# A change to a kernel

A Trainium2 kernel in raw Bass. Each change is traced through the code before it is run; then its result is given, and at the end why.

## The inputs

The reference program's inputs, by name, type and shape:

~~~text
x: float32 [8, 56, 256]
ctx_1024: float32 [8, 1500, 128]
mask_BxS2_bf1: bool [8, 1500]
L0_xattn_Wq: float32 [256, 2048]
L0_xattn_Wk: float32 [128, 2048]
L0_xattn_Wv: float32 [128, 2048]
L0_xattn_Wo: float32 [2048, 256]
L0_xattn_gq: float32 [128]
L0_xattn_gk: float32 [128]
L0_ffn_w_fc: float32 [1024, 256]
L0_ffn_w_proj: float32 [256, 1024]
L1_xattn_Wq: float32 [256, 2048]
L1_xattn_Wk: float32 [128, 1024]
L1_xattn_Wv: float32 [128, 1024]
L1_xattn_Wo: float32 [2048, 256]
L1_ffn_gate_w: float32 [8, 256]
L1_ffn_w_gate: float32 [8, 256, 176]
L1_ffn_w_up: float32 [8, 256, 176]
L1_ffn_w_down: float32 [8, 176, 256]
L1_ffn_sw_gate: float32 [256, 352]
L1_ffn_sw_up: float32 [256, 352]
L1_ffn_sw_down: float32 [352, 256]
~~~

## The kernel

This version passes the check below. Parts that the changes do not touch are left out, as marked.

~~~python
import math
from contextlib import ExitStack
import concourse.bass as bass
from concourse import mybir
ALU = mybir.AluOpType
ACT = mybir.ActivationFunctionType
AX = mybir.AxisListType
F32 = mybir.dt.float32
F16 = mybir.dt.float16
U8 = mybir.dt.uint8
B, SQ, DM = 8, 56, 256
SK, CD = 1500, 128
H, HD = 16, 128
KV1 = 8
KP, KT = 125, 12
NT, TP = 4, 112
TOK = NT * TP
KK = DM // 128
HU = 8
QU = HU * SQ
QJ = QU // TP
NU = B * H // HU
SW = KT * QU
FF = 4 * DM
FO = FF // 128
E, EI = 8, 176
IT = 88
NHT = E * EI // IT
NST = 2 * EI // IT
EXPG = 3
NC = KT // EXPG
CH = EXPG * QU
NSC = 2
SHIFT = 11 * math.log(2.0)
NEG = -1.0e30
def wait(eng, sem, value):
    if isinstance(value, int) and value <= 0:
        return
    eng.wait_ge(sem, value)
def build(nc, x, ctx, mask, Wq0, Wk0, Wv0, Wo0, gq, gk, w_fc, w_proj,
          Wq1, Wk1, Wv1, Wo1, gate_w, w_gate, w_up, w_down, sw_gate, sw_up, sw_down, out):
    with ExitStack() as st:
        def sb(name, shape, dt=F32):
            return st.enter_context(nc.sbuf_tensor(name, shape, dt))
        def ps(name, shape, dt=F32):
            return st.enter_context(nc.psum_tensor(name, shape, dt))
        def sem(name):
            return st.enter_context(nc.semaphore(name))
        ctx_flat = sb("ctx16", [128, B * 2 * KT * CD], F16)[:, :]
        ctx16 = ctx_flat.rearrange("p (b l t c) -> p b l t c", b=B, l=2, t=KT)
        ctxT_flat = sb("ctxT", [128, 2 * B * KT * KP], F16)[:, :]
        ctxT = ctxT_flat.rearrange("p (l b t n) -> p l b t n", l=2, b=B, t=KT)
        S_flat = sb("S", [128, 2 * SW])[:, :]
        S = S_flat.rearrange("p (r n) -> p r n", r=2)
        qk_flat = sb("qk", [128, B * 2 * 2 * QU], F16)[:, :]
        qk = qk_flat.rearrange("p (g b l n) -> p b g l n", b=B, g=2, l=2)
        acT = qk_flat.bitcast(F32).rearrange("p (g b n) -> p b g n", b=B, g=2)
# ... lines 58 to 60 left out
        xn_flat = sb("xn", [128, NT * DM])[:, :]
        xn = xn_flat[0:TP].rearrange("p (j d) -> p j d", j=NT)
        xnT = sb("xnT", [128, KK, TOK])
        ident = sb("ident", [128, 128])
        ident16 = sb("ident16", [128, 128], F16)
        ones = sb("ones", [128, 128])
        ones16 = sb("ones16", [128, 128], F16)
        macc = sb("macc", [KP, QU])
        msp = sb("msp", [KP, QU])
        mcol = sb("mcol", [TP, QJ])
        dacc = xn_flat[0:KP, 0:QU]
        rden = xn_flat[:, QU:2 * QU]
        ssq, krstd, ktmp = [t.rearrange("p (t h) -> p t h", t=KT) for t in (
            xnT[0:KP, :, :].rearrange("p k n -> p (k n)")[:, CH // 2:CH // 2 + KT * HU],
            xnT[0:KP, :, :].rearrange("p k n -> p (k n)")[:, CH // 2 + KT * HU:CH // 2 + 2 * KT * HU],
            wbuf[0:KP, SW + CH // 2:SW + CH // 2 + KT * HU])]
        mask_u8 = sb("mask_u8", [KP, B, KT], U8)
        mask_f = sb("mask_f", [KP, B, KT])
        half_bias = sb("half_bias", [KP, B + 3, KT])
        shift = sb("shift", [128, 1])
        mbias = sb("mbias", [KP, 3, KT])
# ... lines 82 to 97 left out
        p_hi = [wbuf[0:KP, SW:SW + CH // 2].bitcast(F16).rearrange("p (t n) -> p t n", t=EXPG),
                xnT[0:KP, :, :].rearrange("p k n -> p (k n)")[:, 0:CH // 2].bitcast(F16)
                .rearrange("p (t n) -> p t n", t=EXPG)]
        def chunk(slot, c):
            return slots[slot][0:KP, c * CH:(c + 1) * CH].rearrange("p (t n) -> p t n", t=EXPG)
        def p_lo(slot, c):
            return slots[slot][0:KP, c * CH:c * CH + CH // 2].bitcast(F16).rearrange("p (t n) -> p t n", t=EXPG)
        def tiles(slot):
            return slots[slot][0:KP].rearrange("p (t n) -> p t n", t=KT)
        def slot_of(l, u):
            return (0, 2)[u % 2] if l == 0 else u % 3
        wq_sb = S0[:, 0:KK * H * HD].rearrange("p (k n) -> p k n", k=KK)
# ... lines 110 to 158 left out
        pk = ps("pk", [128, 2, 1024])
        praw = ps("praw", [128, 2, 512])
        pA = ps("pA", [128, 512])
        pB = ps("pB", [128, 512])
        pA16 = pA[:, :].bitcast(F16)
        pB16 = pB[:, :].bitcast(F16)
        bank = [pk[:, 0, 0:512], pk[:, 0, 512:1024], pk[:, 1, 0:512], pk[:, 1, 512:1024]]
        PV0, DEN0 = pB[:, 0:QU], pA[:, 0:QU]
        def banks1(g):
            return bank[g][:, 0:QU], bank[2 + g][:, 0:QU]
        def fold_bank(l, n):
            return (praw[:, n % 2, :] if l == 0 or n % 4 < 2 else (pA, pB)[n % 2][:, :])[:, 0:TOK]
        ld_x, ld_g, ld_wk, ld_wq, ld_mask = sem("ld_x"), sem("ld_g"), sem("ld_wk"), sem("ld_wq"), sem("ld_mask")
        ld_ctx = [sem(f"ld_ctx{b}") for b in range(B)]
        ld_wvo = [sem(f"ld_wvo{l}") for l in range(2)]
        ld_wo_hi = [sem(f"ld_wo_hi{l}") for l in range(2)]
        ld_ffn, ld_wq1, ld_wk1, ld_moe, ld_wd = sem("ld_ffn"), sem("ld_wq1"), sem("ld_wk1"), sem("ld_moe"), sem("ld_wd")
        idz, consts, chain, pchain = sem("idz"), sem("consts"), sem("chain"), sem("pchain")
        ln_var, ln_rstd, xn_ready, xnT_ps, xnT_ready = (sem("ln_var"), sem("ln_rstd"), sem("xn_ready"),
# ... lines 178 to 188 left out
        class Attn:
            def __init__(self, l):
# ... lines 191 to 194 left out
                self.mcol = sem(f"mcol{l}")
                self.mbc = sem(f"mbc{l}")
                self.msp = sem(f"msp{l}")
                self.sub = sem(f"sub{l}")
                self.exp = sem(f"exp{l}")
                self.hi = sem(f"hi{l}")
                self.dsum = sem(f"dsum{l}")
                self.lo = sem(f"lo{l}")
                self.pv = sem(f"pv{l}")
                self.rden = sem(f"rden{l}")
                self.ac = sem(f"ac{l}")
                self.oT_ps = sem(f"oT_ps{l}")
                self.oT = sem(f"oT{l}")
                self.y = sem(f"y{l}")
                self.x = sem(f"x{l}")
        at = [Attn(0), Attn(1)]
        wabs, wsum_ps, gam_ready, tern, ternT_ps, ternT = (sem("wabs"), sem("wsum_ps"), sem("gam_ready"),
                                                          sem("tern"), sem("ternT_ps"), sem("ternT"))
        z_ready, zT_ps, zT_hi, zT_lo = sem("z_ready"), sem("zT_ps"), sem("zT_hi"), sem("zT_lo")
# ... lines 214 to 222 left out
        def _(sp):
# ... lines 224 to 233 left out
            for b in range(2, B):
                wait(sp, ctxT_ps, 3 * (b - 1))
                wait(sp, ctx_lo, b - 1)
                sp.dma_start(stage[0:KP, b % 2], cv[:, b]).then_inc(ld_ctx[b], 16)
            wait(sp, k_ps, NU * KT)
            wait(sp, k_red, NU * KT)
            sp.dma_start(wv_sb, Wv0.rearrange("c (h d) -> c h d", h=H)).then_inc(ld_wvo[0], 16)
            wo0_v = Wo0.rearrange("(h d) n -> d h n", h=H)
            sp.dma_start(wo_lo, wo0_v[:, 0:HU, :]).then_inc(ld_wvo[0], 16)
            wait(sp, at[0].pv, NC * (NU - 1))
            sp.dma_start(wo_hi[0], wo0_v[:, HU:H, :]).then_inc(ld_wo_hi[0], 16)
            wait(sp, at[0].pv, NC * NU)
            sp.dma_start(wfc_sb, w_fc.rearrange("(o p) d -> p o d", p=128)).then_inc(ld_ffn, 16)
            sp.dma_start(wpj_sb, w_proj.rearrange("(o p) d -> p o d", p=128)).then_inc(ld_ffn, 16)
# ... lines 248 to 250 left out
            sp.dma_start(wq_sb, Wq1.rearrange("(k p) n -> p k n", p=128)).then_inc(ld_wq1, 16)
            wait(sp, at[1].pv, NC * (NU - 2))
            sp.dma_start(wv_sb[:, 0:KV1, :], Wv1.rearrange("c (h d) -> c h d", h=KV1)).then_inc(ld_wvo[1], 16)
            wo1_v = Wo1.rearrange("(h d) n -> d h n", h=H)
            sp.dma_start(wo_lo, wo1_v[:, 0:HU, :]).then_inc(ld_wvo[1], 16)
            wait(sp, at[1].pv, NC * (NU - 1))
            sp.dma_start(wo_hi[1], wo1_v[:, HU:H, :]).then_inc(ld_wo_hi[1], 16)
            wait(sp, at[1].raw, NU * KT)
            for e in range(E):
                sp.dma_start(wg_sb[:, e], w_gate[e].rearrange("(k p) i -> p k i", p=128)).then_inc(ld_moe, 16)
# ... lines 261 to 263 left out
            sp.dma_start(gw_sb, gate_w).then_inc(ld_moe, 16)
            wait(sp, at[1].pv, NC * NU)
            sp.dma_start(wd_sb[:, 0:NHT, :], w_down.rearrange("e (a p) d -> p (e a) d", p=IT)).then_inc(ld_wd, 16)
            sp.dma_start(wd_sb[:, NHT:NHT + NST, :], sw_down.rearrange("(a p) d -> p a d", p=IT)).then_inc(ld_wd, 16)
# ... lines 268 to 272 left out
        def _(pool):
# ... lines 274 to 281 left out
            pool.memset(ones16[:, :], 1.0).then_inc(consts, 1)
            pool.memset(shift[:, :], SHIFT).then_inc(consts, 1)
            pool.memset(half_bias[:, B:B + 3, :], 0.0).then_inc(consts, 1)
            pool.wait_ge(consts, 7)
            def ln_pow(n):
                pool.wait_ge(ln_var, n + 1)
                pool.tensor_tensor(lnr[:, :], lnv[:, :], mhalf[0:TP, :].broadcast_to([TP, NT]), ALU.pow).then_inc(ln_rstd, 1)
# ... lines 289 to 295 left out
            def subtract0(u, slot, c):
                pool.tensor_tensor(chunk(slot, c), chunk(slot, c),
                                   msp[:, :].unsqueeze(1).broadcast_to([KP, EXPG, QU]),
                                   ALU.subtract).then_inc(at[0].sub, 1)
# ... lines 300 to 313 left out
            def low_halves(l, u, slot, c):
                a = at[l]
                pool.wait_ge(a.hi, NC * u + c + 1)
                if c < NSC:
                    pool.wait_ge(a.dsum, (NSC * EXPG - 1) * u + c * EXPG + EXPG - 1)
                pool.tensor_tensor(p_lo(slot, c), chunk(slot, c), p_hi[c % 2], ALU.subtract).then_inc(a.lo, 1)
            def unit0(u, slot, first):
                pool.wait_ge(at[0].msp, u + 1)
                subtract0(u, slot, 0)
                for c in range(NC):
                    if c + 1 < NC:
                        subtract0(u, slot, c + 1)
                    if c < NSC:
                        sum_weights(0, u, slot, c, first)
                    low_halves(0, u, slot, c)
# ... lines 329 to 335 left out
            def mask_context(b):
                for l in range(2):
                    pool.tensor_tensor(ctx16[0:KP, b, l], ctx16[0:KP, b, l],
                                       mask_f[:, b, :].unsqueeze(2).broadcast_to([KP, KT, CD]),
                                       ALU.mult).then_inc(ctx_masked, 1)
# ... lines 341 to 346 left out
            def mask_bias(b, mb):
                pool.tensor_tensor(mbias[:, mb, :], half_bias[:, b, :], half_bias[:, b, :],
                                   ALU.add).then_inc(mbias_ready, 1)
            def unit1(b, g, mb, slot, first=False):
                u = 2 * b + g
                for c in range(NC):
                    if c < NSC:
                        sum_weights(1, u, slot, c, first)
                    low_halves(1, u, slot, c)
                if g == 1:
                    pool.wait_ge(at[1].score, KT * (u + 1))
                    mask_bias(b + 3, mb)
            for b in range(3):
# ... lines 360 to 362 left out
            with pool.Fori(0, 2) as i:
                for k in range(6):
                    unit1(3 * i + 2 + k // 2, k % 2, (2 + k // 2) % 3, slot_of(1, 4 + k))
            pool.wait_ge(at[1].raw, NU * KT)
            pool.memset(tri, 1.0).then_inc(pchain, 1)
            pool.wait_ge(pchain, 1)
# ... lines 369 to 372 left out
        def _(pe):
            def transpose(out_, in_, idn):
                k = in_.shape[0]
                return pe.transpose(out_, in_, idn[0:k, 0:k])
            def stream_T(n, ready, count):
                wait(pe, ready, count)
                for k in range(KK):
                    for j in range(NT):
                        mm = transpose(bank[2 + k][:, j * TP:(j + 1) * TP], xn[:, j, k * 128:(k + 1) * 128], ident)
                    mm.then_inc(xnT_ps, 1)
# ... lines 383 to 390 left out
            def context_T(b):
                pe.wait_ge(ld_ctx[b], 16)
                for q in range(3):
                    n = 3 * b + q
                    wait(pe, ctxT_lo, n - 1)
                    for i in range(4):
                        mm = transpose(praw[:, n % 2, i * KP:(i + 1) * KP], stage[0:KP, b % 2, 4 * q + i, :], ident)
                    mm.then_inc(ctxT_ps, 1)
            stream_T(0, xn_ready, NT)
            def fold(l, g):
                for i in range(HU):
                    n = l * H + g * HU + i
                    wait(pe, qk_lo, n - (1 if l == 0 else 3))
                    h = g * HU + i
                    w = wkT[0][:, h, :] if l == 0 else wkT[1][:, h // 2, :]
                    if l == 0 and i == 0:
                        pe.wait_ge(ctxT_lo, 12 + 12 * g)
                    pe.matmul(fold_bank(l, n), w, qT[l][:, i, :], start=True, stop=True).then_inc(qk_ps, 1)
            def queries(i):
                g, j = i // NT, i % NT
                wait(pe, qn_ready, i - 1)
                for n in range(2):
                    for k in range(KK):
                        mm = pe.matmul(pk[0:TP, i % 2, n * 512:(n + 1) * 512], xnT[:, k, j * TP:(j + 1) * TP],
                                       wq_sb[:, k, g * 1024 + n * 512:g * 1024 + (n + 1) * 512],
                                       start=(k == 0), stop=(k == KK - 1))
                mm.then_inc(q_ps, 1)
# ... lines 418 to 435 left out
                    mm.then_inc(qT_ps, 1)
                if i == NT - 1:
                    pe.wait_ge(qT_ready, 2 * NT)
                    fold(0, 0)
            def keys(b, g, before=None):
                u = 2 * b + g
                for t in range(KT):
                    if before:
                        before(t)
                    wait(pe, k_sq, u * KT + t - 1)
                    for n in range(2):
                        o = pk[0:KP, t % 2, n * 512:(n + 1) * 512]
                        c0 = g * 1024 + n * 512
                        for i, (lc, lw) in enumerate(((0, 0), (0, 1), (1, 0))):
                            mm = pe.matmul(o, ctxT[:, lc, b, t, :], wk16[:, lw, c0:c0 + 512],
                                           start=(i == 0), stop=(i == 2))
                    mm.then_inc(k_ps, 1)
            def scores(l, b, g, before=None):
                a, u = at[l], 2 * b + g
                for t in range(KT):
                    if before:
                        before(t)
                    wait(pe, a.score, u * KT + t - 1)
                    for i, (lc, lq) in enumerate(((0, 0), (0, 1), (1, 0))):
                        mm = pe.matmul(praw[0:KP, t % 2, 0:QU], ctxT[:, lc, b, t, :], qk[:, b, g, lq, :],
                                       start=(i == 0), stop=(i == 2))
                    mm.then_inc(a.raw, 1)
            def max_T(l, u):
                a = at[l]
                pe.wait_ge(a.mstep, (KT - 1) * (u + 1))
                for j in range(QJ):
                    mm = transpose(pA[0:TP, j * KP:(j + 1) * KP], macc[:, j * TP:(j + 1) * TP], ident)
                mm.then_inc(a.maccT, 1)
            def max_spread(l, u):
                a = at[l]
                pe.wait_ge(a.mcol, u + 1)
                for j in range(QJ):
                    mm = pe.transpose((pA, pB)[l][0:KP, j * TP:(j + 1) * TP], mcol[:, j:j + 1].broadcast_to([TP, KP]),
                                      ident[0:TP, 0:TP])
                mm.then_inc(a.mbc, 1)
            def weights(l, slot, c, den, stop):
                for t in range(EXPG):
                    pe.matmul(den, ones16[0:KP, :], p_hi[c % 2][:, t, :], start=False, stop=False)
                    mm = pe.matmul(den, ones16[0:KP, :], p_lo(slot, c)[:, t, :], start=False,
                                   stop=stop and t == EXPG - 1)
                return mm
            def attend(l, b, g, slot, c, pv, den, last=False):
                a, u = at[l], 2 * b + g
                if c == 0:
                    wait(pe, a.ac, u - l)
                pe.wait_ge(a.hi, NC * u + c + 1)
                for t in range(EXPG):
                    for lc in range(2):
                        pe.matmul(pv, ctx16[0:KP, b, lc, EXPG * c + t, :], p_hi[c % 2][:, t, :],
                                  start=(c == 0 and t == 0 and lc == 0), stop=False)
                pe.wait_ge(a.lo, NC * u + c + 1)
                for t in range(EXPG):
                    mm = pe.matmul(pv, ctx16[0:KP, b, 0, EXPG * c + t, :], p_lo(slot, c)[:, t, :],
                                   start=False, stop=(c == NC - 1 and t == EXPG - 1))
                if c == (NC - 1 if l == 0 else NSC):
                    if l == 0:
                        wait(pe, a.msp, (NU if last else u + 2))
                    pe.wait_ge(a.dsum, (NSC * EXPG - 1) * (u + 1))
                    pe.matmul(den, ones[0:KP, :], dacc, start=True, stop=False)
                if l == 1 and c >= NSC:
                    mm = weights(l, slot, c, den, c == NC - 1)
                if l == 0 and c == NC - 1:
                    for d in range(NSC, NC):
                        mm = weights(l, slot, d, den, d == NC - 1)
                mm.then_inc(a.pv, 1)
            pe.wait_ge(wk_lo, 1)
            pe.wait_ge(qn_ready, 2 * NT)
            keys(0, 0)
            pe.wait_ge(qT_ready, 4 * NT)
            fold(0, 1)
            pe.wait_ge(qk_lo, H)
            pe.wait_ge(ctx_lo, B)
            def step0(b, g, n):
                u = 2 * b + g
                bp, gp = (b, 0) if g == 1 else (b - 1, 1)
                def in_scores(t):
                    if t == 3 and n != 0:
                        max_spread(0, u - 1)
                    if t == 7 and n not in (0, 1):
                        attend(0, b - 1, g, slot_of(0, g), NC - 1, PV0, DEN0)
                def in_keys(t):
                    if t in (4, 9) and n != 0:
                        attend(0, bp, gp, slot_of(0, gp), t // 5, PV0, DEN0)
                scores(0, b, g, in_scores)
                if n != -1:
                    bn, gn = (b, 1) if g == 0 else (b + 1, 0)
                    keys(bn, gn, in_keys)
                else:
                    in_keys(4)
                    in_keys(9)
                if n != 0:
                    attend(0, bp, gp, slot_of(0, gp), 2, PV0, DEN0)
                    if n != 1:
                        pe.wait_ge(at[0].rden, u - 1)
                max_T(0, u)
            for g in range(2):
                step0(0, g, g)
            with pe.Fori(1, B - 1) as b:
                nc.disable_value_cache = True
                for g in range(2):
                    step0(b, g, None)
                nc.disable_value_cache = False
            step0(B - 1, 0, None)
            step0(B - 1, 1, -1)
            max_spread(0, NU - 1)
            attend(0, B - 1, 0, slot_of(0, 0), NC - 1, PV0, DEN0)
            for c in range(NC):
                if c == NC - 1:
                    pe.wait_ge(at[0].rden, NU - 1)
                attend(0, B - 1, 1, slot_of(0, 1), c, PV0, DEN0, last=True)
            def project(l):
                a = at[l]
                pe.wait_ge(a.ac, NU)
                pe.wait_ge(ld_wvo[l], 32)
                for h in range(H + 1):
                    if h < H:
                        wait(pe, a.oT, h - 1)
                        g, i = h // HU, h % HU
                        w = wv_sb[:, h, :] if l == 0 else wv_sb[:, h // 2, :]
                        pe.matmul(praw[:, h % 2, 0:TOK].rearrange("p (b q) -> p b q", b=B), w,
                                  acT[:, :, g, i * SQ:(i + 1) * SQ],
                                  start=True, stop=True).then_inc(a.oT_ps, 1)
                    if h > 0:
                        pe.wait_ge(a.oT, h)
                        if h == HU + 1:
                            pe.wait_ge(ld_wo_hi[l], 16)
                        w = wo_lo[:, h - 1, :] if h <= HU else wo_hi[l][:, h - 1 - HU, :]
                        for j in range(NT):
                            mm = pe.matmul(bank[j][0:TP, 0:DM], oT[l][:, (h - 1) % 2, j * TP:(j + 1) * TP],
                                           w, start=(h == 1), stop=(h == H))
                        if h == H:
                            mm.then_inc(a.y, 1)
                    if l == 0 and h == HU:
                        pe.wait_ge(wabs, 2)
                        pe.matmul(pA[:, 0:2], ones[:, :], wsum[:, :], start=True, stop=True).then_inc(wsum_ps, 1)
            project(0)
            pe.wait_ge(gam_ready, 1)
# ... lines 578 to 639 left out
            def step1(b, g, slot, n):
                u = 2 * b + g
                def in_scores(t):
                    if t == 2 and n >= 1:
                        max_T(1, u - 1)
                    if t == 5 and n >= 1:
                        if n >= 2:
                            pe.wait_ge(at[1].sub, NC * (u - 1))
                        max_spread(1, u - 1)
                    if t > 0 and t % EXPG == 0 and n >= 2:
                        attend(1, b - 1, g, (slot + 1) % 3, t // EXPG - 1, *banks1(g))
                scores(1, b, g, in_scores)
                if n >= 2:
                    attend(1, b - 1, g, (slot + 1) % 3, NC - 1, *banks1(g))
            for u in range(4):
                step1(u // 2, u % 2, slot_of(1, u), u)
            with pe.Fori(0, 2) as i:
                nc.disable_value_cache = True
                for k in range(6):
                    step1(3 * i + 2 + k // 2, k % 2, slot_of(1, 4 + k), 9)
                nc.disable_value_cache = False
            max_T(1, NU - 1)
            for c in range(NC):
                attend(1, B - 1, 0, slot_of(1, NU - 2), c, *banks1(0))
                if c == 0:
                    pe.wait_ge(at[1].sub, NC * (NU - 1))
                    max_spread(1, NU - 1)
            for c in range(NC):
                attend(1, B - 1, 1, slot_of(1, NU - 1), c, *banks1(1))
            project(1)
# ... lines 670 to 706 left out
        def _(act):
            act.wait_ge(ld_wk, 16)
            act.activation(wk16[:, 0, :], wk_sb, ACT.Copy, scale=16.0).then_inc(wk_hi, 1)
            def context_hi(b):
                for q in range(3):
                    n = 3 * b + q
                    act.wait_ge(ctxT_ps, n + 1)
                    act.activation(ctxT[:, 0, b, 4 * q:4 * q + 4, :].rearrange("p t n -> p (t n)"),
                                   praw[:, n % 2, 0:4 * KP], ACT.Copy).then_inc(ctxT_hi, 1)
            def stream_copy(n):
                for k in range(KK):
                    act.wait_ge(xnT_ps, KK * n + k + 1)
                    act.activation(xnT[:, k, :], bank[2 + k][:, 0:TOK], ACT.Copy).then_inc(xnT_ready, 1)
            stream_copy(0)
            def fold_hi(l, g):
                for i in range(HU):
                    n = l * H + g * HU + i
                    act.wait_ge(qk_ps, n + 1)
                    act.activation(qk[:, :, g, 0, i * SQ:(i + 1) * SQ],
                                   fold_bank(l, n).rearrange("p (b q) -> p b q", b=B),
                                   ACT.Copy).then_inc(qk_hi, 1)
# ... lines 728 to 741 left out
                        act.activation(qT[0][:, 4 * n:4 * n + 4, j * TP:(j + 1) * TP],
                                       pt[:, 0:4 * TP].rearrange("p (h t) -> p h t", h=4),
                                       ACT.Copy).then_inc(qT_ready, 1)
                if g == 0:
                    fold_hi(0, 0)
            def square(u, t):
                act.wait_ge(k_ps, u * KT + t + 1)
                wait(act, k_red, u * KT + t - 1)
                act.activation(sq[0:KP, t % 2, :], pk[0:KP, t % 2, :], ACT.Square).then_inc(k_sq, 1)
            def exps(l, u, slot, c, first=False):
                a = at[l]
                act.wait_ge(a.sub, u * NC + c + 1)
                act.activation(chunk(slot, c), chunk(slot, c), ACT.Exp, bias=shift[0:KP, :]).then_inc(a.exp, 1)
                if not first or c > 1:
                    act.wait_ge(a.pv, NC * u + (max(0, c - 1) if l == 0 else c - 1))
                act.wait_ge(a.exp, u * NC + c + 1)
                act.activation(p_hi[c % 2], chunk(slot, c), ACT.Copy).then_inc(a.hi, 1)
            def copy_max(u):
                act.wait_ge(at[0].mbc, u + 1)
                act.activation(msp[:, :], pA[0:KP, 0:QU], ACT.Copy).then_inc(at[0].msp, 1)
            def key_r0(u):
                act.wait_ge(k_var, u + 1)
                act.activation(ktmp[:, :, :], ssq[:, :, :], ACT.Ln).then_inc(k_ln, 1)
                act.wait_ge(k_ln, u + 1)
                act.activation(krstd[:, :, :], ktmp[:, :, :], ACT.Exp, scale=-0.5).then_inc(k_r0, 1)
            act.wait_ge(wkT_ps, 4)
            act.wait_ge(wk_lo, 1)
# ... lines 769 to 773 left out
            def step0(b, g, n):
                u = 2 * b + g
                def exps0(c):
                    if n != 0:
                        exps(0, u - 1, slot_of(0, 1 - g), c, n == 1)
                if n != 0:
                    copy_max(u - 1)
                exps0(0)
                for t in range(KT):
                    if n != -1:
                        square(u + 1, t)
                    if t in (1, 6, 10):
                        exps0((1, 6, 10).index(t) + 1)
                if n != -1:
                    key_r0(u + 1)
            for g in range(2):
                step0(0, g, g)
            with act.Fori(1, B - 1) as b:
                for g in range(2):
                    step0(b, g, None)
            step0(B - 1, 0, None)
            step0(B - 1, 1, -1)
            copy_max(NU - 1)
            for c in range(NC):
                exps(0, NU - 1, slot_of(0, 1), c)
            def project(l):
                a = at[l]
                for h in range(H):
                    act.wait_ge(a.oT_ps, h + 1)
                    act.activation(oT[l][:, h % 2, :], praw[:, h % 2, 0:TOK], ACT.Copy).then_inc(a.oT, 1)
                    if l == 0 and h in (3, 5):
                        i = (h - 3) // 2
                        act.wait_ge(ld_ffn, 32)
                        wait(act, wabs, i)
                        act.activation(wabs_out, (wfc_sb, wpj_sb)[i].rearrange("p o d -> p (o d)"), ACT.Abs,
                                       accum_out=wsum[:, i:i + 1]).then_inc(wabs, 1)
            project(0)
            for k in range(KK):
                act.wait_ge(xnT_ps, KK + k + 1)
                act.activation(zT[:, 0, k, :], bank[2 + k][:, 0:TOK], ACT.Copy).then_inc(zT_hi, 1)
            act.wait_ge(gam_ready, 1)
            for j in range(NT):
                act.wait_ge(h_ps, j + 1)
                act.activation(hbuf[:, j, :], pk[0:TP, j % 2, :], ACT.Gelu, scale=gam[0:TP, 0:1]).then_inc(h_act, 1)
            for o in range(FO):
                act.wait_ge(hT_ps, o + 1)
                act.activation(hT16[:, 0, o, :], praw[:, o % 2, 0:TOK], ACT.Copy).then_inc(hT_hi, 1)
            for k in range(KK):
                act.wait_ge(xnT_ps, 2 * KK + k + 1)
                act.activation(xnT[:, k, :], bank[2 + k][:, 0:TOK], ACT.Copy).then_inc(xnT_ready, 1)
            for g in range(2):
                for i in range(HU):
                    m = g * HU + i
                    act.wait_ge(qT_ps, 16 + m + 1)
                    if g == 1 and i == 0:
                        act.wait_ge(qk_ps, H + HU)
                    act.activation(qT[1][:, i, :], bank[m % 2][:, 0:TOK], ACT.Copy).then_inc(qT_ready, 1)
                fold_hi(1, g)
            def step1(b, g, mb, slot, n):
                a, u = at[1], 2 * b + g
                if g == 0:
                    act.wait_ge(mbias_ready, b + 1)
                for t in range(KT):
                    if n >= 3 and t % EXPG == 0:
                        act.wait_ge(a.pv, NC * (u - 3) + t // EXPG + 1)
                    act.wait_ge(a.raw, u * KT + t + 1)
                    act.activation(tiles(slot)[:, t, :], praw[0:KP, t % 2, 0:QU], ACT.Identity,
                                   bias=mbias[:, mb, t:t + 1], scale=float(HD) ** -0.5).then_inc(a.score, 1)
                    if t % EXPG == EXPG - 1:
                        c = t // EXPG
                        if c < NC - 1 and n >= 2:
                            exps(1, u - 2, (slot + 1) % 3, c + 1, n == 2)
                        if c == NC - 1 and n >= 1:
                            exps(1, u - 1, (slot + 2) % 3, 0, n == 1)
            for u in range(4):
                step1(u // 2, u % 2, u // 2, slot_of(1, u), u)
            with act.Fori(0, 2) as i:
                for k in range(6):
                    step1(3 * i + 2 + k // 2, k % 2, (2 + k // 2) % 3, slot_of(1, 4 + k), 9)
            for c in range(1, NC):
                exps(1, NU - 2, slot_of(1, NU - 2), c)
            for c in range(NC):
                exps(1, NU - 1, slot_of(1, NU - 1), c)
            project(1)
            for k in range(KK):
                act.wait_ge(xnT_ps, 3 * KK + k + 1)
                act.activation(xnT[:, k, :], bank[2 + k][:, 0:TOK], ACT.Copy).then_inc(xnT_ready, 1)
            act.wait_ge(lg_sub, 1)
            act.activation(ex, lg, ACT.Exp).then_inc(lg_exp, 1)
            for n in range(NHT + NST):
                act.wait_ge(gu_ps, n + 1)
                wait(act, moeh, n - 1)
                act.activation(sil[:, n % 2, :], bank[2 * (n % 2)][0:IT, 0:TOK], ACT.Silu).then_inc(silu, 1)
        @block.vector
        def _(dve):
            links = [0]
            def link(ins):
                links[0] += 1
                ins.then_inc(chain, 1)
                dve.wait_ge(chain, links[0])
# ... lines 874 to 891 left out
            dve.wait_ge(ld_g, 32)
            dve.tensor_tensor(g2[:, 2:3], g2[:, 0:1], g2[:, 1:2], ALU.mult).then_inc(g_ready, 1)
            dve.wait_ge(g_ready, 1)
            for q in range(4):
                dve.wait_ge(wkT_ps, q + 1)
                dve.tensor_scalar(wkT[0][:, 4 * q:4 * q + 4, :], bank[q % 2].rearrange("p (h c) -> p h c", h=4),
                                  g2[:, 2:3], None, ALU.mult).then_inc(wkT_ready, 1)
            dve.wait_ge(wk_hi, 1)
            dve.scalar_tensor_tensor(out=wk16[:, 1, :], in0=wk_sb, scalar=16.0, in1=wk16[:, 0, :],
                                     op0=ALU.mult, op1=ALU.subtract).then_inc(wk_lo, 1)
            def context_lo(b):
                for q in range(3):
                    n = 3 * b + q
                    dve.wait_ge(ctxT_hi, n + 1)
                    dve.tensor_tensor(ctxT[:, 1, b, 4 * q:4 * q + 4, :].rearrange("p t n -> p (t n)"),
                                      praw[:, n % 2, 0:4 * KP],
                                      ctxT[:, 0, b, 4 * q:4 * q + 4, :].rearrange("p t n -> p (t n)"),
                                      ALU.subtract).then_inc(ctxT_lo, 1)
            def fold_lo(l, g):
                for i in range(HU):
                    n = l * H + g * HU + i
                    dve.wait_ge(qk_hi, n + 1)
                    dve.tensor_tensor(qk[:, :, g, 1, i * SQ:(i + 1) * SQ],
                                      fold_bank(l, n).rearrange("p (b q) -> p b q", b=B),
                                      qk[:, :, g, 0, i * SQ:(i + 1) * SQ], ALU.subtract).then_inc(qk_lo, 1)
            for g in range(2):
                for j in range(NT):
                    i = g * NT + j
                    dve.wait_ge(q_sq, i + 1)
                    link(dve.tensor_reduce(qss[:, :], qsq.rearrange("p (h d) -> p h d", h=HU), AX.X, ALU.add))
                    dve.tensor_scalar(qvar[:, :], qss[:, :], 1.0 / HD, 1e-5, ALU.mult, ALU.add).then_inc(q_var, 1)
                    context_lo(i)
                    dve.wait_ge(q_rstd, i + 1)
                    wait(dve, qT_ps, 2 * i)
                    dve.tensor_tensor(qn.rearrange("p (h d) -> p h d", h=HU),
                                      pk[0:TP, i % 2, :].rearrange("p (h d) -> p h d", h=HU),
                                      qrstd[:, :].unsqueeze(2).broadcast_to([TP, HU, HD]),
                                      ALU.mult).then_inc(qn_ready, 1)
                if g == 0:
                    fold_lo(0, 0)
# ... lines 932 to 934 left out
            dve.tensor_scalar(half_bias[:, 0:B, :], mask_f[:, :, :], -NEG / 2, NEG / 2, ALU.mult,
                              ALU.add).then_inc(mask_ready, 1)
            def key_sum(u, t):
                dve.wait_ge(k_sq, u * KT + t + 1)
                dve.tensor_reduce(ssq[:, t, :], sq[0:KP, t % 2, :].rearrange("p (h d) -> p h d", h=HU),
                                  AX.X, ALU.add).then_inc(k_red, 1)
            def key_var(u):
                dve.wait_ge(k_red, KT * (u + 1))
                dve.tensor_scalar(ssq[:, :, :], ssq[:, :, :], 1.0 / 256.0, HD * 1e-5, ALU.mult,
                                  ALU.add).then_inc(k_var, 1)
            def max_step(l, u, slot, t):
                a = at[l]
                s = tiles(slot)
                dve.wait_ge(a.score, u * KT + t + 1)
                if t > 1:
                    dve.wait_ge(a.mstep, u * (KT - 1) + t - 1)
                else:
                    wait(dve, a.maccT, u)
                dve.tensor_tensor(macc[:, :], s[:, 0, :] if t == 1 else macc[:, :], s[:, t, :],
                                  ALU.max).then_inc(a.mstep, 1)
            def max_col(l, u):
                a = at[l]
                dve.wait_ge(a.maccT, u + 1)
                dve.tensor_reduce(mcol[:, :], pA[0:TP, 0:QJ * KP].rearrange("p (j s) -> p j s", j=QJ), AX.X,
                                  ALU.max).then_inc(a.mcol, 1)
            def subtract(l, u, slot, c):
                a = at[l]
                if c == 0:
                    dve.wait_ge(a.mbc, u + 1)
                s = chunk(slot, c)
                dve.tensor_tensor(s, s, pB[0:KP, 0:QU].unsqueeze(1).broadcast_to([KP, EXPG, QU]),
                                  ALU.subtract).then_inc(a.sub, 1)
            def finish(l, b, g, pv, den):
                a, u = at[l], 2 * b + g
                dve.wait_ge(a.pv, NC * (u + 1))
                if isinstance(u, int):
                    wait(dve, a.ac, u)
                dve.reciprocal(rden, den).then_inc(a.rden, 1)
                dve.wait_ge(a.rden, u + 1)
                dve.tensor_tensor(acT[:, b, g, :], pv, rden, ALU.mult).then_inc(a.ac, 1)
            def key_newton(u):
                r0, t, v = krstd[:, :, :], ktmp[:, :, :], ssq[:, :, :]
                dve.wait_ge(k_r0, u + 1)
                dve.scalar_tensor_tensor(out=t, in0=r0, scalar=-0.5, in1=r0, op0=ALU.mult,
                                         op1=ALU.mult).then_inc(k_newton, 1)
                dve.wait_ge(k_newton, 2 * u + 1)
                dve.tensor_tensor(t, t, v, ALU.mult).then_inc(k_newton, 1)
                dve.wait_ge(k_newton, 2 * u + 2)
                dve.scalar_tensor_tensor(out=r0, in0=t, scalar=1.5, in1=r0, op0=ALU.add,
                                         op1=ALU.mult).then_inc(k_rstd, 1)
            for t in range(KT):
                key_sum(0, t)
# ... lines 987 to 989 left out
            def step0(b, g, n):
                a, u = at[0], 2 * b + g
                s = tiles(slot_of(0, g)).rearrange("p t (h q) -> p t h q", h=HU)
                dve.wait_ge(k_rstd, u + 1)
                if n == 0:
                    dve.wait_ge(qT_ps, 4 * NT)
                    dve.wait_ge(qk_ps, H)
                for t in range(KT):
                    if n not in (0, 1) and t % EXPG == 0 and t // EXPG < NC - 1:
                        dve.wait_ge(a.pv, NC * (u - 2) + (t // EXPG + 1 if t // EXPG < NSC else NC))
                    dve.wait_ge(a.raw, u * KT + t + 1)
                    dve.tensor_tensor(s[:, t, :, :], praw[0:KP, t % 2, 0:QU].rearrange("p (h q) -> p h q", h=HU),
                                      krstd[:, t, :].unsqueeze(2).broadcast_to([KP, HU, SQ]),
                                      ALU.mult).then_inc(a.score, 1)
                if n not in (0, 1):
                    finish(0, b - 1, g, PV0, DEN0)
                m = 1
                if n != -1:
                    for t in range(KT):
                        key_sum(u + 1, t)
                        if t in (3, 6, 9):
                            max_step(0, u, slot_of(0, g), m)
                            m += 1
                    key_var(u + 1)
                for t in range(m, KT):
                    max_step(0, u, slot_of(0, g), t)
                if n != -1:
                    key_newton(u + 1)
                max_col(0, u)
            for g in range(2):
                step0(0, g, g)
            with dve.Fori(1, B - 1) as b:
                for g in range(2):
                    step0(b, g, None)
            step0(B - 1, 0, None)
            step0(B - 1, 1, -1)
            for g in range(2):
                finish(0, B - 1, g, PV0, DEN0)
            def residual(l):
                dve.wait_ge(at[l].y, 1)
                for j in range(NT):
                    dve.tensor_tensor(x_sb[:, j, :], bank[j][0:TP, 0:DM], x_sb[:, j, :],
                                      ALU.add).then_inc(at[l].x, 1)
                dve.wait_ge(at[l].x, NT)
            dve.wait_ge(wsum_ps, 1)
            inv = 1.0 / float(FF * DM)
            dve.tensor_scalar(gam[:, :], pA[:, 0:2], inv, None, ALU.mult).then_inc(gam_ready, 1)
            dve.wait_ge(gam_ready, 1)
            dve.tensor_scalar(thr[:, 0, :], gam[:, :], 1e-6, 0.5, ALU.add, ALU.mult)
# ... lines 1039 to 1054 left out
            def clip_absmax(src, j, ready):
                dve.tensor_scalar(src[:, j, :], src[:, j, :], amx[:, j:j + 1], namx[:, j:j + 1],
                                  ALU.min, ALU.max).then_inc(ready, 1)
            def absmax(src):
                for j in range(NT):
                    dve.tensor_reduce(amx[:, j:j + 1], src[:, j, :], AX.X, ALU.max)
                    s = dve.tensor_reduce(namx[:, j:j + 1], src[:, j, :], AX.X, ALU.min)
                link(s)
                link(dve.scalar_tensor_tensor(out=namx[:, :], in0=amx[:, :], scalar=-1.0, in1=namx[:, :],
                                              op0=ALU.mult, op1=ALU.min))
                link(dve.tensor_scalar(amx[:, :], namx[:, :], -1.0, None, ALU.mult))
# ... lines 1066 to 1095 left out
            for j in range(NT):
                dve.wait_ge(f_ps, j + 1)
                dve.scalar_tensor_tensor(out=x_sb[:, j, :], in0=bank[j][0:TP, 0:DM], scalar=gam[0:TP, 1:2],
                                         in1=x_sb[:, j, :], op0=ALU.mult, op1=ALU.add).then_inc(f_done, 1)
            dve.wait_ge(f_done, NT)
            for q in range(2):
                dve.wait_ge(wkT_ps, 5 + q)
                dve.tensor_copy(wkT[1][:, 4 * q:4 * q + 4, :],
                                (pA if q == 0 else pB)[:, :].rearrange("p (h c) -> p h c", h=4)).then_inc(wkT_ready, 1)
            normalise(4, x_sb, xn, 1e-5, xn_ready)
            for g in range(2):
                fold_lo(1, g)
            def step1(b, g, slot, n):
                u = 2 * b + g
                if n >= 2:
                    subtract(1, u - 2, (slot + 1) % 3, NC - 1)
                if n >= 1:
                    max_col(1, u - 1)
                for t in range(1, KT):
                    max_step(1, u, slot, t)
                    if t == 2 and n >= 3:
                        bf, gf = (b - 1, 0) if g == 1 else (b - 2, 1)
                        finish(1, bf, gf, *banks1(gf))
                    if t in (4, 7, 10) and n >= 1:
                        subtract(1, u - 1, (slot + 2) % 3, t // EXPG - 1)
# ... lines 1121 to 1171 left out
_INS = ['x', 'ctx_1024', 'mask_BxS2_bf1', 'L0_xattn_Wq', 'L0_xattn_Wk', 'L0_xattn_Wv', 'L0_xattn_Wo',
# ... lines 1173 to 1175 left out
def kernel(**inputs):
# ... lines 1177 to 1182 left out
    for name in _INS:
# ... lines 1184 to 1187 left out
        args.append(nc.dram_tensor(f"in_{name}_dram", a.shape, _mybir.dt.from_np(a.dtype), kind="ExternalInput").ap())
    out = nc.dram_tensor("out_dram", (B, SQ, DM), F32, kind="ExternalOutput").ap()
# ... lines 1190 to 1193 left out
~~~

## The check

Each version is built for the chip and then run in the instruction-level simulator with its race detector on. The run must end, and the outputs must be finite and agree with the reference within bounds. A version can fail by a data race, a semaphore race, a deadlock, NaN or inf, wrong values, a read of memory that it has not written, or a refusal by the build. The simulator fills memory that was never written with NaN and refuses most reads of bytes that still belong to an earlier tile. The race detector takes semaphore waits and drains, with what follows from them, as order. Queue order serves between TensorE's matmuls and transposes, except in the row-tile case below; on another engine it does not order a compute instruction's write after an earlier compute instruction's read, whatever the distance. It also counts as data races, when nothing orders them, two engines on one PSUM bank and 32-partition quadrant, reads included; two matmuls from different row tiles of one tiling mode into one bank and quadrant; and two Pool instructions in which different Q7 cores both read or both write the same 16 partitions, the cores being counted from each operand's start partition. A wait on an engine's compute instruction covers its earlier compute instructions. Most reads of SBUF or PSUM bytes last written under another tensor's name are refused, padding included.

## Change 1, to the kernel above

~~~diff
--- before.py
+++ after.py
@@ -69,7 +69,6 @@
         msp = sb("msp", [KP, QU])
         mcol = sb("mcol", [TP, QJ])
         dacc = xn_flat[0:KP, 0:QU]
-        rden = xn_flat[:, QU:2 * QU]
         ssq, krstd, ktmp = [t.rearrange("p (t h) -> p t h", t=KT) for t in (
             xnT[0:KP, :, :].rearrange("p k n -> p (k n)")[:, CH // 2:CH // 2 + KT * HU],
             xnT[0:KP, :, :].rearrange("p k n -> p (k n)")[:, CH // 2 + KT * HU:CH // 2 + 2 * KT * HU],
@@ -165,7 +164,9 @@
         bank = [pk[:, 0, 0:512], pk[:, 0, 512:1024], pk[:, 1, 0:512], pk[:, 1, 512:1024]]
         PV0, DEN0 = pB[:, 0:QU], pA[:, 0:QU]
         def banks1(g):
-            return bank[g][:, 0:QU], bank[2 + g][:, 0:QU]
+            return bank[g][:, 0:QU], bank[2][:, 0:QU]
+        def raw_bank(l, t):
+            return (praw[:, t % 2, :] if l == 0 else (praw[:, 0, :], praw[:, 1, :], bank[3])[t % 3])[0:KP, 0:QU]
         def fold_bank(l, n):
             return (praw[:, n % 2, :] if l == 0 or n % 4 < 2 else (pA, pB)[n % 2][:, :])[:, 0:TOK]
         ld_x, ld_g, ld_wk, ld_wq, ld_mask = sem("ld_x"), sem("ld_g"), sem("ld_wk"), sem("ld_wq"), sem("ld_mask")
@@ -201,7 +202,6 @@
                 self.dsum = sem(f"dsum{l}")
                 self.lo = sem(f"lo{l}")
                 self.pv = sem(f"pv{l}")
-                self.rden = sem(f"rden{l}")
                 self.ac = sem(f"ac{l}")
                 self.oT_ps = sem(f"oT_ps{l}")
                 self.oT = sem(f"oT{l}")
@@ -442,6 +442,7 @@
                 for t in range(KT):
                     if before:
                         before(t)
+                    nc.disable_value_cache = True
                     wait(pe, k_sq, u * KT + t - 1)
                     for n in range(2):
                         o = pk[0:KP, t % 2, n * 512:(n + 1) * 512]
@@ -450,14 +451,15 @@
                             mm = pe.matmul(o, ctxT[:, lc, b, t, :], wk16[:, lw, c0:c0 + 512],
                                            start=(i == 0), stop=(i == 2))
                     mm.then_inc(k_ps, 1)
+                    nc.disable_value_cache = False
             def scores(l, b, g, before=None):
                 a, u = at[l], 2 * b + g
                 for t in range(KT):
                     if before:
                         before(t)
-                    wait(pe, a.score, u * KT + t - 1)
+                    wait(pe, a.score, u * KT + t - (1 if l == 0 else 2))
                     for i, (lc, lq) in enumerate(((0, 0), (0, 1), (1, 0))):
-                        mm = pe.matmul(praw[0:KP, t % 2, 0:QU], ctxT[:, lc, b, t, :], qk[:, b, g, lq, :],
+                        mm = pe.matmul(raw_bank(l, t), ctxT[:, lc, b, t, :], qk[:, b, g, lq, :],
                                        start=(i == 0), stop=(i == 2))
                     mm.then_inc(a.raw, 1)
             def max_T(l, u):
@@ -481,6 +483,7 @@
                 return mm
             def attend(l, b, g, slot, c, pv, den, last=False):
                 a, u = at[l], 2 * b + g
+                nc.disable_value_cache = True
                 if c == 0:
                     wait(pe, a.ac, u - l)
                 pe.wait_ge(a.hi, NC * u + c + 1)
@@ -503,6 +506,7 @@
                     for d in range(NSC, NC):
                         mm = weights(l, slot, d, den, d == NC - 1)
                 mm.then_inc(a.pv, 1)
+                nc.disable_value_cache = False
             pe.wait_ge(wk_lo, 1)
             pe.wait_ge(qn_ready, 2 * NT)
             keys(0, 0)
@@ -514,9 +518,11 @@
                 u = 2 * b + g
                 bp, gp = (b, 0) if g == 1 else (b - 1, 1)
                 def in_scores(t):
-                    if t == 3 and n != 0:
+                    if t == 2 and n != 0:
+                        max_T(0, u - 1)
+                    if t == 4 and n != 0:
                         max_spread(0, u - 1)
-                    if t == 7 and n not in (0, 1):
+                    if t == 8 and n not in (0, 1):
                         attend(0, b - 1, g, slot_of(0, g), NC - 1, PV0, DEN0)
                 def in_keys(t):
                     if t in (4, 9) and n != 0:
@@ -530,23 +536,17 @@
                     in_keys(9)
                 if n != 0:
                     attend(0, bp, gp, slot_of(0, gp), 2, PV0, DEN0)
-                    if n != 1:
-                        pe.wait_ge(at[0].rden, u - 1)
-                max_T(0, u)
             for g in range(2):
                 step0(0, g, g)
             with pe.Fori(1, B - 1) as b:
-                nc.disable_value_cache = True
                 for g in range(2):
                     step0(b, g, None)
-                nc.disable_value_cache = False
             step0(B - 1, 0, None)
             step0(B - 1, 1, -1)
+            max_T(0, NU - 1)
             max_spread(0, NU - 1)
             attend(0, B - 1, 0, slot_of(0, 0), NC - 1, PV0, DEN0)
             for c in range(NC):
-                if c == NC - 1:
-                    pe.wait_ge(at[0].rden, NU - 1)
                 attend(0, B - 1, 1, slot_of(0, 1), c, PV0, DEN0, last=True)
             def project(l):
                 a = at[l]
@@ -654,10 +654,8 @@
             for u in range(4):
                 step1(u // 2, u % 2, slot_of(1, u), u)
             with pe.Fori(0, 2) as i:
-                nc.disable_value_cache = True
                 for k in range(6):
                     step1(3 * i + 2 + k // 2, k % 2, slot_of(1, 4 + k), 9)
-                nc.disable_value_cache = False
             max_T(1, NU - 1)
             for c in range(NC):
                 attend(1, B - 1, 0, slot_of(1, NU - 2), c, *banks1(0))
@@ -748,14 +746,18 @@
                 act.wait_ge(k_ps, u * KT + t + 1)
                 wait(act, k_red, u * KT + t - 1)
                 act.activation(sq[0:KP, t % 2, :], pk[0:KP, t % 2, :], ACT.Square).then_inc(k_sq, 1)
-            def exps(l, u, slot, c, first=False):
+            def exponential(l, u, slot, c):
+                act.wait_ge(at[l].sub, u * NC + c + 1)
+                act.activation(chunk(slot, c), chunk(slot, c), ACT.Exp, bias=shift[0:KP, :]).then_inc(at[l].exp, 1)
+            def high_half(l, u, slot, c, first=False):
                 a = at[l]
-                act.wait_ge(a.sub, u * NC + c + 1)
-                act.activation(chunk(slot, c), chunk(slot, c), ACT.Exp, bias=shift[0:KP, :]).then_inc(a.exp, 1)
                 if not first or c > 1:
                     act.wait_ge(a.pv, NC * u + (max(0, c - 1) if l == 0 else c - 1))
                 act.wait_ge(a.exp, u * NC + c + 1)
                 act.activation(p_hi[c % 2], chunk(slot, c), ACT.Copy).then_inc(a.hi, 1)
+            def exps(l, u, slot, c, first=False):
+                exponential(l, u, slot, c)
+                high_half(l, u, slot, c, first)
             def copy_max(u):
                 act.wait_ge(at[0].mbc, u + 1)
                 act.activation(msp[:, :], pA[0:KP, 0:QU], ACT.Copy).then_inc(at[0].msp, 1)
@@ -782,10 +784,11 @@
                 for t in range(KT):
                     if n != -1:
                         square(u + 1, t)
-                    if t in (1, 6, 10):
-                        exps0((1, 6, 10).index(t) + 1)
+                    if t in (1, 6):
+                        exps0((1, 6).index(t) + 1)
                 if n != -1:
                     key_r0(u + 1)
+                exps0(NC - 1)
             for g in range(2):
                 step0(0, g, g)
             with act.Fori(1, B - 1) as b:
@@ -837,14 +840,15 @@
                     if n >= 3 and t % EXPG == 0:
                         act.wait_ge(a.pv, NC * (u - 3) + t // EXPG + 1)
                     act.wait_ge(a.raw, u * KT + t + 1)
-                    act.activation(tiles(slot)[:, t, :], praw[0:KP, t % 2, 0:QU], ACT.Identity,
+                    act.activation(tiles(slot)[:, t, :], raw_bank(1, t), ACT.Identity,
                                    bias=mbias[:, mb, t:t + 1], scale=float(HD) ** -0.5).then_inc(a.score, 1)
-                    if t % EXPG == EXPG - 1:
-                        c = t // EXPG
-                        if c < NC - 1 and n >= 2:
-                            exps(1, u - 2, (slot + 1) % 3, c + 1, n == 2)
-                        if c == NC - 1 and n >= 1:
-                            exps(1, u - 1, (slot + 2) % 3, 0, n == 1)
+                    c = t // EXPG + 1
+                    v, sv, c = (u - 2, (slot + 1) % 3, c) if c < NC else (u - 1, (slot + 2) % 3, 0)
+                    if n >= (2 if c > 0 else 1):
+                        if t % EXPG == 0:
+                            exponential(1, v, sv, c)
+                        if t % EXPG == 1:
+                            high_half(1, v, sv, c, n == (2 if c > 0 else 1))
             for u in range(4):
                 step1(u // 2, u % 2, u // 2, slot_of(1, u), u)
             with act.Fori(0, 2) as i:
@@ -967,11 +971,7 @@
             def finish(l, b, g, pv, den):
                 a, u = at[l], 2 * b + g
                 dve.wait_ge(a.pv, NC * (u + 1))
-                if isinstance(u, int):
-                    wait(dve, a.ac, u)
-                dve.reciprocal(rden, den).then_inc(a.rden, 1)
-                dve.wait_ge(a.rden, u + 1)
-                dve.tensor_tensor(acT[:, b, g, :], pv, rden, ALU.mult).then_inc(a.ac, 1)
+                dve.tensor_tensor(acT[:, b, g, :], pv, den, ALU.divide).then_inc(a.ac, 1)
             def key_newton(u):
                 r0, t, v = krstd[:, :, :], ktmp[:, :, :], ssq[:, :, :]
                 dve.wait_ge(k_r0, u + 1)
@@ -998,24 +998,21 @@
                     if n not in (0, 1) and t % EXPG == 0 and t // EXPG < NC - 1:
                         dve.wait_ge(a.pv, NC * (u - 2) + (t // EXPG + 1 if t // EXPG < NSC else NC))
                     dve.wait_ge(a.raw, u * KT + t + 1)
-                    dve.tensor_tensor(s[:, t, :, :], praw[0:KP, t % 2, 0:QU].rearrange("p (h q) -> p h q", h=HU),
+                    dve.tensor_tensor(s[:, t, :, :], raw_bank(0, t).rearrange("p (h q) -> p h q", h=HU),
                                       krstd[:, t, :].unsqueeze(2).broadcast_to([KP, HU, SQ]),
                                       ALU.mult).then_inc(a.score, 1)
+                    if t == 1 and n != 0:
+                        max_col(0, u - 1)
                 if n not in (0, 1):
                     finish(0, b - 1, g, PV0, DEN0)
-                m = 1
+                for t in range(KT):
+                    if n != -1:
+                        key_sum(u + 1, t)
+                    if t > 0:
+                        max_step(0, u, slot_of(0, g), t)
                 if n != -1:
-                    for t in range(KT):
-                        key_sum(u + 1, t)
-                        if t in (3, 6, 9):
-                            max_step(0, u, slot_of(0, g), m)
-                            m += 1
                     key_var(u + 1)
-                for t in range(m, KT):
-                    max_step(0, u, slot_of(0, g), t)
-                if n != -1:
                     key_newton(u + 1)
-                max_col(0, u)
             for g in range(2):
                 step0(0, g, g)
             with dve.Fori(1, B - 1) as b:
@@ -1023,6 +1020,7 @@
                     step0(b, g, None)
             step0(B - 1, 0, None)
             step0(B - 1, 1, -1)
+            max_col(0, NU - 1)
             for g in range(2):
                 finish(0, B - 1, g, PV0, DEN0)
             def residual(l):
~~~

### Trace

1. Hunks in order.
 - `rden` (`xn_flat[:, QU:2*QU]`) goes.
 - `banks1(g)` now returns `bank[g]` and the single `bank[2]`. `raw_bank` adds `bank[3]` as a third raw bank in layer 1.
 - Semaphore `rden` goes.
 - `keys` and `attend` carry the value-cache switch; the loops lose it.
 - `scores` uses `raw_bank`, with lag 2 in layer 1.
 - Layer 0 `max_T(0, u-1)` moves to t==2 of the next step, `max_spread` to t==4, the last attend to t==8; the `rden` waits go.
 - `exps` is split; layer 0's `exps0(3)` moves behind `key_r0`; layer 1 runs the Exp at t%3==0 and the Copy at t%3==1.
 - `finish` becomes one divide of `pv` by `den`.
 - DVE layer 0: `max_col(u-1)` follows scale t==1, and key sums and max steps interleave.

2. Layer 0: does the later `max_T` overwrite a live `pA`? In step u, `max_T(0, u-1)` waits mstep >= 11u. DVE runs `finish` of unit u-3 in step u-1 ahead of that step's max steps, so the DEN0 read is covered. `max_spread` waits mcol >= u. `attend(u-2, 3)` waits msp >= u before its `start=True` write to DEN0, which covers `copy_max(u-1)`. At u=1 there is no older DEN0 reader. `pA` stays ordered.

3. Layer 0: can the attend at t==8 lock? DVE scale t=6 waits pv >= 4(u-2)+4, which that attend supplies. PE reaches the hook after the t=7 matmuls, which waited score >= 12u+6, meaning scales 0..5. Those precede the blocked scale 6, so the cycle does not close. The attend also needs hi 4(u-2)+4. That comes at the end of ACT step u-1, behind `key_r0(u)`, whose `key_var(u)` is in DVE step u-1. Nothing there waits for PE step u.

4. Layer 0: do `max_col` and the squares lock? DVE after scale 1 waits maccT >= u. PE issues `max_T` before the t=2 matmuls, having waited only score 12u+0 at t=1. `max_spread` at t==4 follows t=3, which needed score 12u+2, counted before `max_col`. Square 6 precedes `exps0(2)`, which wants pv >= 4(u-1)+1, from the attend at keys t==4. Progress is possible. `mcol` is rewritten only after maccT >= u, and that PE increment covers the earlier `max_spread` reads.

5. Layer 0 tail: `max_T(0,15)` waits mstep 176, then mcol 16, then `attend(14,3)` waits msp 16. `attend(15,0)` waits ac >= 15, so `finish(14)` has read both banks before DEN0 restarts at c=3. With one instruction per finish, ac covers the den read that `rden` used to cover.

6. Key buffers: does the next `key_sum` overwrite `ssq` under `key_newton`? The third Newton instruction waits k_newton 2u+2 for that unit's index, covering the instruction that reads `ssq`. `ktmp` is rewritten after k_var of the next unit, later on DVE. `copy_max(u-1)` follows `exps0(3)` of unit u-2, which waited for all four Pool subtractions that read `msp`. Ordered.

7. Layer 1 raw banks: t uses bank t%3, and PE waits score >= 12u+t-2, so the read of t-3 is done. 12 is divisible by 3, so the rotation holds across units: t=0 of unit u waits 12u-2, and the last reader of `praw[:,0]` was t=9 of u-1, the count 12(u-1)+10 = 12u-2. `bank[3]` no longer holds a denominator. Closed by that count.

8. Layer 1 ACT split: t=0,3,6 give Exp for chunks 1,2,3 of u-2, and t=9 gives chunk 0 of u-1; the Copies are at t=1,4,7,10. `high_half` for chunk c of v=u-2 waits pv >= 4v+c-1. For c=3 at ACT t=7 this is 4v+2, supplied by PE's `attend` c=1 at t==6. For c=2 at ACT t=4 it is 4v+1, supplied at PE t==3. The unit's last attend c=3 follows the scores. No cycle.

9. `finish`: are the new operands legal? `dve.tensor_tensor(acT[:, b, g, :], pv, den, ALU.divide)` takes `pB` and `pA` in layer 0 and two `pk` banks in layer 1, all PSUM. The Trainium skill's PSUM page allows a VectorE instruction at most one tensor input from PSUM; given two, trn2 reads the second as zeros and reports no error. On silicon this would divide by zero. Previously `rden` was in SBUF. Whether the build refuses it or the simulator models the zeros is not shown, so this is a serious second finding without a certain class.

10. Layer 1 denominator: is `bank[2]` free when the next unit restarts it? `attend` with l=1 writes `den` with `start=True` at c == NSC = 2. Its only ac wait is at c==0: `wait(pe, a.ac, u - l)`, so unit v waits ac >= v-1, which is finish(v-2). That sufficed with two alternating den banks. With one bank, finish(v-1), i.e. ac >= v, is required.

11. First real case, v=1: PE step u=3 runs `attend(1, c=2)` at t==9. Its ac wait at c==0 has value 0 and vanishes. DVE runs finish(0) in step 3 after `max_step` t==2. Do other waits cover it?
 - PE `max_T` at t==2 waits mstep 33, from DVE step 2.
 - PE `max_spread` at t==5 waits sub 8 and mcol 3, both incremented at the start of DVE step 3, before finish(0).
 - `hi` 4v+3 = 7 comes from ACT t=4, whose Exp needed sub 7, from DVE step 2 at t==10.
 - Score counts come from ACT, which first needs a DVE event later than finish(0) at t=9: `exponential(2, 0)` waits sub 9, issued at DVE t==4. PE's t==9 hook precedes that; the t=8 matmuls waited only score 36+6.
 - `lo` follows `hi` on Pool; dsum follows Pool's sums. `sum_weights` is partly left out, but nothing printed ties it to ac.
 So the DVE read of `bank[2]` in finish(0) and the PE write of `bank[2]` in attend(1,2) are unordered.

12. A middle trip, v=7, u=9: the c==0 wait is ac >= 6 (finish(5)). finish(6) is in DVE step 9 after t==2; the den restart is at PE t==9. Same gap. In the tail, `attend(15, 2)` has waited only ac >= 14, and finish(14) sits in left-out lines. Ordinarily DVE may get there first, but the detector needs an order, and both touch the same bank and quadrants.

13. Weighing: layer 0's moves, the third raw bank and the ACT split hold. The shared denominator bank lacks an ordering wait in every steady layer-1 step, which a happens-before detector meets on any schedule. The double-PSUM divide could surface earlier as a build refusal or inf, but its handling is not printed. The forecast is a data race on `bank[2]` between `finish` and the next unit's denominator matmul.

Verdict before the run: it fails with a data race (chance of passing: 5 in 100).

### Result

The version was refused by the build.

~~~text
AssertionError: tensor_tensor: in0 and in1 cannot both be in PSUM; an instruction reads at most one non-scalar input from PSUM (copy one to SBUF first)
  line 871, in build: @block.vector
  line 1020, in _: step0(b, g, None)
  line 1007, in step0: finish(0, b - 1, g, PV0, DEN0)
  line 974, in finish: dve.tensor_tensor(acT[:, b, g, :], pv, den, ALU.divide).then_inc(a.ac, 1)
~~~

## Trying a fix

Step 9 found it: at line 974, called from line 1007, in0 `pv` (`pB`) and in1 `den` (`pA`) are both PSUM. The reciprocal must pass through SBUF `rden`, with its semaphore. Steps 10 to 12 also require `ac >= u` before layer 1 restarts `bank[2]`.

~~~diff
--- before.py
+++ after.py
@@ -70,4 +70,5 @@
         mcol = sb("mcol", [TP, QJ])
         dacc = xn_flat[0:KP, 0:QU]
+        rden = xn_flat[:, QU:2 * QU]
         ssq, krstd, ktmp = [t.rearrange("p (t h) -> p t h", t=KT) for t in (
             xnT[0:KP, :, :].rearrange("p k n -> p (k n)")[:, CH // 2:CH // 2 + KT * HU],
@@ -203,4 +204,5 @@
                 self.lo = sem(f"lo{l}")
                 self.pv = sem(f"pv{l}")
+                self.rden = sem(f"rden{l}")
                 self.ac = sem(f"ac{l}")
                 self.oT_ps = sem(f"oT_ps{l}")
@@ -499,4 +501,6 @@
                     if l == 0:
                         wait(pe, a.msp, (NU if last else u + 2))
+                    else:
+                        wait(pe, a.ac, u)
                     pe.wait_ge(a.dsum, (NSC * EXPG - 1) * (u + 1))
                     pe.matmul(den, ones[0:KP, :], dacc, start=True, stop=False)
@@ -972,5 +976,9 @@
                 a, u = at[l], 2 * b + g
                 dve.wait_ge(a.pv, NC * (u + 1))
-                dve.tensor_tensor(acT[:, b, g, :], pv, den, ALU.divide).then_inc(a.ac, 1)
+                if isinstance(u, int):
+                    wait(dve, a.ac, u)
+                dve.reciprocal(rden, den).then_inc(a.rden, 1)
+                dve.wait_ge(a.rden, u + 1)
+                dve.tensor_tensor(acT[:, b, g, :], pv, rden, ALU.mult).then_inc(a.ac, 1)
             def key_newton(u):
                 r0, t, v = krstd[:, :, :], ktmp[:, :, :], ssq[:, :, :]
~~~

Each `finish` instruction now has one PSUM input, and `rden` orders the pair. At PE t==9, `ac >= u` needs `finish(u-1)`, which Vector reaches after max step 2 of the same step; its `pv` count comes from the step before, so no cycle closes. Between finishes, `mstep` waits protect the reuse of `rden`. Left-out tail lines and register use under the moved value-cache switch remain the risks. Chance of passing: 80 in 100.

The patched version passed the check.

The run confirms that the operands now build and that the whole version passes; it was not run on a chip. It cures the fault but gives up the single divide and the removal of `rden`. "must pass through SBUF `rden`" is too strong for the printed message alone: copying `den` to SBUF would also clear that assertion. For back-to-back layer 0 tail finishes, `wait(dve, a.ac, u)`, not `mstep`, protects `rden`. The added PE wait, which also awaits the multiply, was never tested alone.

## Why change 1 failed

The deciding rule is that one VectorE instruction reads at most one tensor input from PSUM; the Trainium skill's PSUM page states it. `den` is `QU` wide, so it is no scalar operand. Before the change, `dve.reciprocal(rden, den)` read PSUM once and wrote SBUF, so the multiply had only `pv` there. Layer 1 would have broken the same rule through `*banks1(gf)`.

On a chip. The build refuses this version, so no program exists and nothing reaches a chip.

The trace in hindsight. Step 9 found the two PSUM inputs and cited the rule, then closed with "a serious second finding without a certain class", saying that it was not shown whether the build refuses. The check itself lists "a refusal by the build" among the failures, and the memory of each operand is printed, so the illegal pair was certain. Step 13 compounded this by ranking a race above it, although the detector works only on a program that has been built.

The second finding, in steps 10 to 12, follows from the printed waits, but `sum_weights` is partly left out and the layer 1 tail finishes are not printed, and no run tested the finding alone. The patched version closes that gap with `wait(pe, a.ac, u)` before the `start=True` matmul.

To carry over. When a change gives a VectorE instruction new inputs, as in folding a reciprocal and multiply into one divide, list the memory of each tensor input. Two in PSUM break the rule; here the build refused them, and a refusal comes before any race. Where two alternating denominator banks become one, recount the wait before the next `start=True` write.
